# A change to a kernel

A Trainium2 kernel in raw Bass. Each change is traced through the code before it is run; then its result is given, and at the end why.

## The inputs

From the reference program:

~~~python
kernel_name = 'mk_adaln_d4_jaxref_r8_5e1dcc'
~~~

The reference program's inputs, by name, type and shape:

~~~text
L0_attn_hidden_states: float32 [4, 512, 256]
L0_attn_conv_w: float32 [8192, 1, 4]
L0_attn_w_qkv: float32 [256, 8192]
L0_attn_w_z: float32 [256, 4096]
L0_attn_w_b: float32 [256, 32]
L0_attn_w_a: float32 [256, 32]
L0_attn_w_out: float32 [4096, 256]
L0_attn_dt_bias: float32 [32]
L0_attn_A_log: float32 [32]
L0_attn_norm_w: float32 [128]
L0_ffn_gate_w: float32 [16, 256]
L0_ffn_w1: bfloat16 [16, 176, 256]
L0_ffn_w2: bfloat16 [16, 256, 176]
L0_ffn_w3: bfloat16 [16, 176, 256]
L0_ffn_sw1: bfloat16 [352, 256]
L0_ffn_sw2: bfloat16 [256, 352]
L0_ffn_sw3: bfloat16 [352, 256]
L0_c: float32 [4, 256]
L0_wmod: float32 [256, 1536]
L1_attn_wq: float32 [256, 3072]
L1_attn_wkv_a: float32 [256, 128]
L1_attn_kv_norm_w: float32 [64]
L1_attn_wkv_b: float32 [64, 4096]
L1_attn_wo: float32 [2048, 256]
L1_ffn_wq_gate: int32 [704, 256]
L1_ffn_s_gate: float32 [704]
L1_ffn_wq_up: int32 [704, 256]
L1_ffn_s_up: float32 [704]
L1_ffn_wq_down: int32 [256, 704]
L1_ffn_s_down: float32 [256]
L1_c: float32 [4, 256]
L1_wmod: float32 [256, 1536]
L2_attn_Wq_w: float32 [256, 256]
L2_attn_Wq_b: float32 [256]
L2_attn_Wo_w: float32 [256, 256]
L2_attn_Wo_b: float32 [256]
L2_attn_rms_w: float32 [256]
L2_ffn_select_weight: float32 [8, 256, 8]
L2_ffn_select_mean_diff: float32 [8, 256]
L2_ffn_imp_center: float32 [8]
L2_ffn_imp_slope: float32 [8]
L2_ffn_lora_update: float32 [8, 256, 8]
L2_ffn_lora_degen: float32 [8, 256, 8]
L2_ffn_bias_w: float32 [8, 256]
L2_ffn_debias_w: float32 [8, 256]
L2_c: float32 [4, 256]
L2_wmod: float32 [256, 1536]
L3_attn_Wq: float32 [256, 256]
L3_attn_Wk: float32 [256, 256]
L3_attn_Wv: float32 [256, 256]
L3_attn_Wo: float32 [256, 256]
L3_ffn_W1: float32 [1024, 256]
L3_ffn_W2: float32 [256, 1024]
L3_ffn_W3: float32 [1024, 256]
L3_c: float32 [4, 256]
L3_wmod: float32 [256, 1536]
~~~

## The kernel

This version passes the check below. Parts that the changes do not touch are left out, as marked.

~~~python
from contextlib import ExitStack
import numpy as np
import concourse.bass as bass
from concourse import mybir
ALU = mybir.AluOpType
ACT = mybir.ActivationFunctionType
AX_X = mybir.AxisListType.X
F32 = mybir.dt.float32
BF16 = mybir.dt.bfloat16
I32 = mybir.dt.int32
P = 128
NB, S, D = 4, 512, 256
LAYERS = 4
NC = S // P
KD = D // P
HALF = P // 2
NEG = -1.0e30
KH, RPH, DH = 16, 2, 128
# ... lines 19 to 30 left out
def after(eng, sem, count):
    if count > 0:
        eng.wait_ge(sem, count)
# ... lines 34 to 37 left out
class Phase:
    def __init__(self, nc, name):
        self.nc, self.name, self.ctx = nc, name, ExitStack()
        self.sems = []
    def __enter__(self):
        return self
    def sb(self, name, shape, dt=F32):
        return self.ctx.enter_context(self.nc.sbuf_tensor(f"{self.name}_{name}", shape, dt))
    def sem(self, name):
        s = self.ctx.enter_context(self.nc.semaphore(f"{self.name}_{name}"))
        self.sems.append(s)
        return s
    def clear(self):
        ids = sorted(s.num for s in self.sems)
        start = ids[0]
        for a, b in zip(ids, ids[1:] + [None]):
            if b != a + 1:
                self.nc.gpsimd.sem_clear(range(start, a + 1))
                start = b
        self.nc.all_engine_barrier()
    def __exit__(self, *e):
        return self.ctx.__exit__(*e)
class Core:
    def __init__(self, nc, ctx, dram):
        self.nc, self.dram = nc, dram
        sb = lambda n, s, dt=F32: ctx.enter_context(nc.sbuf_tensor(n, s, dt))
# ... lines 64 to 70 stand in the diff
        self.gt = sb("mask_gt", [P, P])
        self.neglt = sb("mask_neglt", [P, P])
        self.causal = sb("mask_causal", [P, P])
        self.blockneg = sb("mask_block", [P, P])
        self.hmask = sb("head_mask", [P, P // DK2])
        self.ident_h = sb("ident_half", [P, P], BF16)
        self.causal_h = sb("mask_causal_half", [P, P], BF16)
        self.blockneg_h = sb("mask_block_half", [P, P], BF16)
        self.ones = sb("ones", [P, P])
# ... lines 80 to 203 stand in the diff
    NT = NB * NC
    with Phase(nc, f"ln{layer}{half}") as ph:
        st = ph.sb("stats", [P, NT, 6])
        mv = ph.sb("mv", [P, NT, 2])
        ve = ph.sb("var_eps", [P, NT])
        rstd = ph.sb("rstd", [P, NT])
        xn = ph.sb("xn", [P, 4, D])
        stats, aggr, vare, rs = ph.sem("stats"), ph.sem("aggr"), ph.sem("vare"), ph.sem("rs")
        normed, turned, kept, gate_in = ph.sem("normed"), ph.sem("turned"), ph.sem("kept"), ph.sem("gate_in")
        with nc.Block() as block:
            fetch = (layer, 1) if half == 0 else (layer + 1, 0)
# ... lines 215 to 221 stand in the diff
                    sp.wait_ge(gate_in, 16)
            @block.vector
            def _(dve):
                for t in range(NT):
                    dve.bn_stats(st[:, t, :], k.x[:, t // NC, t % NC, :]).then_inc(stats, 1)
                for t in range(NT):
                    dve.wait_ge(stats, t + 1)
                    dve.bn_aggr(mv[:, t, :], st[:, t, :]).then_inc(aggr, 1)
                dve.wait_ge(aggr, NT)
# ... lines 231 to 237 left out
            def _(pool):
                pool.wait_ge(vare, 1)
                pool.tensor_tensor(rstd[:, :], ve[:, :], k.nhalf[:, 0:NT], ALU.pow).then_inc(rs, 1)
                if fill:
                    fill(pool)
            @block.tensor
            def _(pe):
                for t in range(NT):
                    b, c = t // NC, t % NC
                    if c == 0:
                        after(pe, kept, KD * (b - 1))
                    pe.wait_ge(normed, t + 1)
                    for f in range(KD):
                        last = pe.transpose(k.bank[2 * f + b % 2][:, c * P:(c + 1) * P], xn[:, t % 4, f * P:(f + 1) * P],
                                            k.ident[:, :])
                    last.then_inc(turned, 1)
            @block.scalar
            def _(act):
                for b in range(NB):
                    act.wait_ge(turned, NC * (b + 1))
                    for f in range(KD):
                        act.activation(k.hT[:, f, b, :], k.bank[2 * f + b % 2][:, :], ACT.Identity,
                                       bias=k.mod[:, layer, 2 * half, f, b:b + 1],
                                       scale=k.mod[:, layer, 2 * half + 1, f, b:b + 1]).then_inc(kept, 1)
        ph.clear()
def add_gated(dve, k, half, b, banks, tmp, tmp_s, out_s, n0):
    for i in range(2):
        g = k.gate[:, half, b, :] if isinstance(b, int) else k.gate[:, half, bass.ds(b, 1), :].rearrange("p o d -> p (o d)")
# ... lines 266 to 272 left out
def finish(k):
    nc = k.nc
    with Phase(nc, "finish") as ph:
        stored = ph.sem("stored")
        with nc.Block() as block:
            @block.sync
            def _(sp):
                sp.dma_start(k.dram["out"].rearrange("b (t p) d -> p b t d", p=P), k.x[:, :, :, :]).then_inc(stored, 16)
                sp.wait_ge(stored, 16)
def delta_gates(k, gates, rates):
    nc, d = k.nc, k.dram
    H = KH * RPH
    with Phase(nc, "gates") as ph:
        w = ph.sb("w", [P, KD, 2 * H])
        rows = ph.sb("rows", [P, 2, H])
# ... lines 288 to 295 left out
        loaded, proj, taken, rate_s = ph.sem("loaded"), ph.sem("proj"), ph.sem("taken"), ph.sem("rate")
        step, expd, sums, exps = ph.sem("step"), ph.sem("expd"), ph.sem("sums"), ph.sem("exps")
        sig, ex_s, turned, row_s, stored = (ph.sem(n) for n in ("sig", "ex", "turned", "row", "stored"))
        flat = lambda t: t[:, :, :, :].rearrange("p h c b -> p (h c b)")
        with nc.Block() as block:
            @block.sync
            def _(sp):
                sp.dma_start(w[:, :, :], d["L0_wba"].rearrange("(k p) n -> p k n", p=P)).then_inc(loaded, 16)
                sp.dma_start(rows[:, 0, :], d["L0_attn_dt_bias"].partition_broadcast(P)).then_inc(loaded, 16)
                sp.dma_start(rows[:, 1, :], d["L0_attn_A_log"].partition_broadcast(P)).then_inc(loaded, 16)
                sp.wait_ge(row_s, 2)
                out = rates.rearrange("k j c (b t) -> (k j c b) t", b=NB)
                sp.dma_start(out[0:4 * P].rearrange("(m p) t -> p m t", p=P), exT[:, :, :]).then_inc(stored, 16)
                sp.dma_start(out[4 * P:], exT[0:RPH * NC * NB, 0, :]).then_inc(stored, 16)
                sp.wait_ge(stored, 32)
            @block.tensor
            def _(pe):
# ... lines 313 to 321 left out
                g = gates[:, :, 0, :, :].rearrange("p h c b -> p h (c b)")
                for i, m in enumerate((k.le, k.gt, k.ones)):
# ... lines 324 to 326 left out
                for m in range(4):
                    last = pe.transpose(k.bank[7][:, m * P:(m + 1) * P], flat(ex)[:, m * P:(m + 1) * P], k.ident[:, :])
                last.then_inc(turned, 1)
            @block.scalar
            def _(act):
                act.wait_ge(loaded, 48)
                act.activation(rate[:, :], rows[:, 1, :], ACT.Exp).then_inc(rate_s, 1)
                act.wait_ge(step, 1)
                act.activation(flat(t1), flat(t0), ACT.Exp).then_inc(expd, 1)
                act.wait_ge(step, 17)
                act.activation(ex[:, :, :, :].rearrange("p h c b -> p h (c b)"),
                               gates[:, :, 0, :, :].rearrange("p h c b -> p h (c b)"), ACT.Exp).then_inc(ex_s, 1)
# ... lines 339 to 343 left out
                act.activation(gates[:, :, 1, :, :], gates[:, :, 1, :, :], ACT.Sigmoid).then_inc(sig, 1)
            @block.vector
            def _(dve):
                for b in range(NB):
                    dve.wait_ge(proj, b + 1)
                    bank = k.bank[b][:, 0:NC * 2 * H].rearrange("p (c h) -> p h c", h=2 * H)
                    dve.tensor_copy(gates[:, :, 1, :, b], bank[:, 0:H, :]).then_inc(taken, 1)
# ... lines 351 to 384 left out
def delta_heads(k):
    with Phase(k.nc, "delta") as ph:
        gates = ph.sb("gates", [P, (KH + 1) * RPH, 5, NC, NB])
# ... lines 388 to 402 left out
def delta_pipeline(k, ph, gates, rates):
    nc, d = k.nc, k.dram
    sb, sem = ph.sb, ph.sem
# ... lines 406 to 443 left out
    bank = k.bank
# ... lines 445 to 466 left out
    def raw(q, n):
# ... lines 468 to 488 left out
    def project(pe, q, n):
        N = count(q, n)
# ... lines 491 to 503 left out
        for kk in range(KD):
# ... lines 505 to 726 left out
    def tap(act, q, n):
        N = count(q, n)
# ... lines 729 to 735 left out
        act.activation(raw(q, n), pj_bank(n), ACT.Copy, scale=taps(n)[:, TAPS - 1:TAPS]).then_inc(s["a_pj"], 1)
    def silu(act, q, n):
        N = count(q, n)
        act.wait_ge(s["v_cv"], N + 1)
        act.activation(raw(q, n), raw(q, n), ACT.Silu).then_inc(s["a_si"], 1)
# ... lines 741 to 754 left out
    def v_scaled(act, t, j):
# ... lines 756 to 761 left out
        for b in range(NB):
            last = act.activation(vs[j][:, b, :], bank[R_BANK[j]][:, b * P:(b + 1) * P], ACT.Copy,
                                  scale=vsc[:, par, c, b:b + 1])
        last.then_inc(h["a_vs"], 1)
    def turned_start(act, t, j):
        act.wait_ge(hs[j]["t_flip"], t + 1)
        act.activation(turn[j][:, CT, :, :], pow_bank(j), ACT.Copy).then_inc(hs[j]["a_ct"], 1)
    def keep_power(act, t, i, j):
        act.wait_ge(s["t_c"], 5 * t + i + 1)
        act.activation(power(i + 1, j)[:, :, :], pow_bank(j), ACT.Copy).then_inc(hs[j]["a_c"], 1)
    def keep_turned(act, t, i, j):
        act.wait_ge(s["t_q"], 5 * t + i + 1)
        act.activation(turn[j][:, CT, :, :], turn_bank(j)[:, :, 1 - T_AT[i], :], ACT.Copy).then_inc(hs[j]["a_ct"], 1)
    def first_block(act, t, j):
        act.wait_ge(s["t_t11"], t + 1)
        act.activation(c_even[j][LO, :, :], turn_bank(j)[LO, :, 0, :], ACT.Copy).then_inc(hs[j]["a_t11"], 1)
# ... lines 778 to 780 left out
        for half in halves:
            last = act.activation(ttb[j][half, :, half], pow_bank(j)[half, :, :], ACT.Copy)
        last.then_inc(hs[j]["a_inv"], 1)
    def left_copy(act, t, j):
        act.wait_ge(s["t_xs"], t + 1)
        act.activation(off[j][HI, :, :], turn_bank(j)[HI, :, 0, :], ACT.Copy).then_inc(hs[j]["a_xs"], 1)
    def corner_copy(act, t, j):
        act.wait_ge(s["t_u12"], t + 1)
        act.activation(ttb[j][LO, :, HI], pow_bank(j)[LO, :, :], ACT.Copy).then_inc(hs[j]["a_u12"], 1)
    def qk_copy(act, t):
        act.wait_ge(s["t_qk"], order(t) + 1)
        for j in HEADS: after(act, hs[j]["p_pt"], t + 1)
        act.activation(qkm[:, :, :], b4(R_BANK[1]), ACT.Copy).then_inc(s["a_qk"], 1)
    def z_copy(act, t, j):
# ... lines 795 to 798 left out
        act.activation(zz[j][:, :, :], b4(R_BANK[j]), ACT.Copy).then_inc(h["a_zs"], 1)
# ... lines 800 to 806 left out
    def y_copy(act, t, j):
# ... lines 808 to 811 left out
        act.activation(ww[j][:, :, :], b4(R_BANK[j]), ACT.Copy).then_inc(hs[j]["a_yt"], 1)
# ... lines 813 to 893 left out
    def convolve(dve, q, n):
        N = count(q, n)
# ... lines 896 to 902 left out
    def norms(dve, q, n):
        N = turned(q, n)
# ... lines 905 to 931 left out
    def kk_mask(dve, t):
        dve.wait_ge(s["t_kk"], order(t) + 1)
        for j in HEADS: after(dve, hs[j]["p_nt"], t + 1)
        dve.tensor_tensor(kkm[:, :, :], b4(R_BANK[0]), mask_bc(k.neglt[:, :], NB), ALU.mult).then_inc(s["v_kk"], 1)
# ... lines 936 to 949 left out
        for half in halves:
# ... lines 951 to 957 left out
        old, new, add = turn[j][:, TS[i], :, :], turn[j][:, TS[i + 1], :, :], turn_bank(j)[:, :, T_AT[i], :]
# ... lines 959 to 1171 left out
        def _(pe):
            pe.wait_ge(s["kq_in"], 32)
            for n in range(V_ITEMS, ITEMS):
                project(pe, -1, n)
            for n in range(2 * NC):
                turn_kq(pe, -1, n)
            kk_prod(pe, -1)
            qk_prod(pe, -1)
        @block.scalar
        def _(act):
            act.wait_ge(s["kq_in"], 32)
            for n in range(V_ITEMS, ITEMS):
                tap(act, -1, n)
                silu(act, -1, n)
            act.wait_ge(s["init_s"], len(zeroed))
            for n in range(2 * NC):
                squares(act, -1, n)
            qk_copy(act, -1)
# ... lines 1190 to 1202 left out
        def _(pool):
            for v in zeroed:
                pool.memset(v[tuple([slice(None)] * len(v.shape))], 0.0).then_inc(s["init_s"], 1)
            pool.memset(kq[:, 1, :, :, S - P:], 0.0)
            pool.memset(gates[:, KH * RPH:, :, :, :], 0.0)
            pool.wait_ge(s["init_s"], len(zeroed))
            next_gates(pool, -1, 0)
            for j in HEADS: injected(pool, -1, j)
            value_scale(pool, -1)
            query_scale(pool, -1)
# ... lines 1213 to 1246 left out
            def _(pe):
                for t in range(STAGES):
                    tensor_stage(pe, t)
            @block.scalar
            def _(act):
                for t in range(STAGES):
                    scalar_stage(act, t)
            @block.vector
            def _(dve):
                for t in range(STAGES):
                    vector_stage(dve, t)
            @block.gpsimd
            def _(pool):
                for t in range(STAGES):
                    pool_stage(pool, t, kh)
# ... lines 1262 to 1264 left out
        def _(pe):
            for j in HEADS: v_turn(pe, 0, j)
            for f in (ks, z_prod, qs, pu):
                for j in HEADS: f(pe, 0, j)
            for j in HEADS: y_turn(pe, 0, j, more=False)
            for j in HEADS: w_out(pe, 0, j)
        @block.scalar
        def _(act):
            for f in (v_scaled, z_copy, mean_sq, y_copy):
                for j in HEADS: f(act, 0, j)
        @block.vector
        def _(dve):
            for f in (rhs, q_state, output):
                for j in HEADS: f(dve, 0, j)
            collect(dve, 0)
        @block.gpsimd
        def _(pool):
            rms(pool, 0)
            for j in HEADS: normed(pool, 0, j)
# ... lines 1284 to 1289 left out
        sl = ph.sb("silu", [P, 2, S])
# ... lines 1291 to 1294 left out
        bank = k.bank
# ... lines 1296 to 1319 left out
            def _(act):
                for n in range(every):
                    m = n % tiles
                    act.wait_ge(up_s, n + 1)
                    after(act, hid_s, n - 1)
                    sc = silu_scale[:, m:m + 1] if silu_scale is not None else 1.0
                    act.activation(sl[:, n % 2, :], bank[n % 2][:, :], ACT.Silu, scale=sc).then_inc(silu_s, 1)
# ... lines 1327 to 1350 left out
        sl = ph.sb("silu", [P, 2, S])
# ... lines 1352 to 1359 left out
        bank = k.bank
# ... lines 1361 to 1433 left out
def experts(k):
# ... lines 1435 to 1437 left out
    with Phase(nc, "moe") as ph:
        w13 = ph.sb("w13", [P, KD, 2, NH0 * P], BF16)
        w2 = ph.sb("w2", [P, NH0, D], BF16)
        spread = ph.sb("spread", [P, NH0 * P], BF16)
        hs = ph.sb("h_split", [P, 3, KD, NB, S], BF16)
        shT = ph.sb("sharesT", [P, NB, S], BF16)
        with Phase(nc, "route") as p2:
# ... lines 1445 to 1454 left out
            loaded, gw_in, cst = (p2.sem(n) for n in ("loaded", "gw_in", "cst"))
# ... lines 1456 to 1460 left out
            part = lambda j, i: hs[:, j, :, 2 * i:2 * i + 2, :].rearrange("p k b n -> p k (b n)")
# ... lines 1462 to 1470 left out
                def _(sp):
                    sp.wait_ge(loaded, 48)
# ... lines 1473 to 1502 left out
                def _(pool):
                    pool.memset(key[:, :, :], -1.0).then_inc(zero, 1)
                    pool.memset(shs[:, :, :], 0.0).then_inc(zero, 1)
                    pool.wait_ge(zero, 2)
                    pool.memset(shs[:, :, 96:97], 1.0).then_inc(zero, 1)
# ... lines 1508 to 1557 left out
        for kk in range(KD):
# ... lines 1559 to 1571 left out
        loaded, made = ph.sem("loaded"), ph.sem("made")
# ... lines 1573 to 1580 left out
            def _(dve):
                dve.wait_ge(loaded, 64)
                dve.tensor_scalar(w[:, :, :, :].rearrange("p k g n -> p (k g n)"), wi[:, :, :, :].rearrange("p k g n -> p (k g n)"),
                                  -128.0, None, ALU.add).then_inc(made, 1)
                dve.tensor_scalar(dw[:, :, :], di[:, :, :], -128.0, None, ALU.add).then_inc(made, 1)
                dve.wait_ge(made, 2)
                dve.tensor_tensor(dw[:, :, :], dw[:, :, :], mask_bc(sd[:, :], NH1), ALU.mult).then_inc(made, 1)
        ph.clear()
        gated_mlp(k, "qmlp_run", NH1, float_up(k, w), dw, silu_scale=su[:, 0, :], up_scale=su[:, 1, :])
def hadamard_mlp(k):
    nc, d = k.nc, k.dram
    with Phase(nc, "hmlp") as ph:
        w = ph.sb("w", [P, KD, 2, HID3])
        dw = ph.sb("dw", [P, NH3, D])
        with Phase(nc, "fwht") as p2:
# ... lines 1596 to 1603 left out
            with nc.Block() as block:
                @block.sync
                def _(sp):
                    sp.wait_ge(up_in, 16)
                @block.vector
                def _(dve):
                    dve.wait_ge(w2_in, 16)
                    for i in range(steps):
                        h = 1 << i
                        src, dst = (va, vb) if i % 2 == 0 else (vb, va)
                        s4 = src[:, :, :].rearrange("p k (n a h) -> p (k n) a h", a=2, h=h)
                        d4 = dst[:, :, :].rearrange("p k (n a h) -> p (k n) a h", a=2, h=h)
                        after(dve, stage, 2 * i)
                        dve.tensor_tensor(d4[:, :, 0, :], s4[:, :, 0, :], s4[:, :, 1, :], ALU.add).then_inc(stage, 1)
                        dve.tensor_tensor(d4[:, :, 1, :], s4[:, :, 0, :], s4[:, :, 1, :], ALU.subtract).then_inc(stage, 1)
                @block.tensor
                def _(pe):
                    pe.wait_ge(stage, 2 * steps)
                    src = va if steps % 2 == 0 else vb
                    for m in range(NH3):
                        for kk in range(KD):
                            last = pe.transpose(k.bank[m // 2][:, (m % 2) * D + kk * P:(m % 2) * D + (kk + 1) * P],
                                                src[:, kk, m * P:(m + 1) * P], k.ident[:, :])
                        if m % 2:
                            last.then_inc(turned, 1)
                @block.scalar
                def _(act):
                    for i in range(NH3 // 2):
                        act.wait_ge(turned, i + 1)
                        act.activation(dw[:, 2 * i:2 * i + 2, :].rearrange("p m n -> p (m n)"), k.bank[i][:, :], ACT.Copy,
                                       scale=HID3 ** -0.5).then_inc(kept, 1)
            p2.clear()
        gated_mlp(k, "hmlp_run", NH3, float_up(k, w), dw)
def attend(k, tag, heads, group, qT, kT, values, oT, blocks=None):
    nc = k.nc
    with Phase(nc, tag) as ph:
# ... lines 1640 to 1654 left out
        bank = k.bank
# ... lines 1656 to 1661 left out
        with nc.Block() as block:
# ... lines 1663 to 1704 left out
            def _(dve):
# ... lines 1706 to 1736 left out
                def scale(h, t):
# ... lines 1738 to 1760 left out
                def _(pool):
                    for h, t in tiles:
                        n = NC * h + t
                        pool.wait_ge(share, n + 1)
                        ev = inner(row(h, t))
                        pool.tensor_tensor(ev, ev, row_bc(bc[:, 1, n % 2, 0:keys(t) // BLOCK], BLOCK), ALU.mult)\
                            .then_inc(scaled, 1)
# ... lines 1768 to 1804 left out
            def _(pe):
                for t in range(NC):
                    for g in range(groups):
                        last = pe.matmul(k.bank[t // 2][:, (t % 2) * D:(t % 2 + 1) * D], oT[:, g, t * P:(t + 1) * P],
                                         wo[:, g, :], start=(g == 0), stop=(g == groups - 1))
                    if t % 2:
                        last.then_inc(done, 1)
# ... lines 1812 to 1824 left out
def latent_attention(k):
    nc, d = k.nc, k.dram
    HG = 2
    with Phase(nc, "mla") as ph:
# ... lines 1829 to 1840 left out
            loaded, q_s, v_s, kept = (p2.sem(n) for n in ("loaded", "q", "v", "kept"))
# ... lines 1842 to 1880 left out
        raw = ph.sb("raw", [P, NC, P])
# ... lines 1882 to 1892 left out
            def _(dve):
                dve.memset(vp[:, :, :, :], 0.0).then_inc(zero, 1)
# ... lines 1895 to 1999 left out
def rotary_prep(k, w, keys, values):
    nc, d = k.nc, k.dram
    G = P // DK2
    with Phase(nc, "rot_prep") as ph:
# ... lines 2004 to 2015 left out
        biased, gated, added, spread = (ph.sem(n) for n in ("biased", "gated", "added", "spread"))
        bank = k.bank
        with nc.Block() as block:
            @block.sync
            def _(sp):
                for b in range(NB):
                    sp.wait_ge(rotated, b + 1)
                    for i in range(HPG):
                        for odd in range(2):
                            dst = keys[32 * i:32 * i + DK2, b * HPG:(b + 1) * HPG, :].rearrange("p (g o) n -> p o g n", o=2)
                            head = HPG * odd + i
                            sp.dma_start(dst[:, odd, :, :], kr[head * DK2:(head + 1) * DK2, b, :, :]).then_inc(spread, 16)
                sp.wait_ge(spread, 16 * 2 * HPG * NB)
# ... lines 2029 to 2063 left out
            def _(act):
                for s in range(NB + 1):
# ... lines 2066 to 2077 left out
                    if s > 0:
# ... lines 2079 to 2090 left out
                        for i in range(2):
                            act.wait_ge(vt, 2 * b + i + 1)
                            act.activation(values[:, b, 2 * i:2 * i + 2, :, 0:DK2].rearrange("p t h n -> p (t h) n"),
                                           bank[2 + i][:, :].rearrange("p (h n) -> p h n", n=DK2), ACT.Copy).then_inc(vts, 1)
            @block.gpsimd
            def _(pool):
                for b in range(NB):
                    pool.wait_ge(sse, b + 1)
                    pool.tensor_tensor(ss[:, 2, b, :], ss[:, 1, b, :], k.nhalf[:, 0:NC], ALU.pow).then_inc(rs, 1)
# ... lines 2100 to 2130 left out
def rotary_attend(k, w, keys, values):
    nc = k.nc
    with Phase(nc, "rot_att") as ph:
# ... lines 2134 to 2136 left out
        raw = ph.sb("weighed", [P, 2, S])
# ... lines 2138 to 2146 left out
        bank = k.bank
# ... lines 2148 to 2173 left out
        with nc.Block() as block:
            @block.tensor
            def _(pe):
                def scores(G, st):
                    for i in range(HPG):
                        after(pe, maxed, nth(G, st, i) - HPG)
                        at = 0
                        rows = keys[32 * i:32 * (i + 1), G, :]
# ... lines 2182 to 2269 left out
            def _(dve):
# ... lines 2271 to 2283 left out
                    dve.scalar_tensor_tensor(own[:, G % 2, :], keys[:, G, :], w["rows"][:, 0:1], ring(("turn", G))[:, :],
                                             ALU.mult, ALU.add).then_inc(shifted, 1)
# ... lines 2286 to 2295 left out
                def add_out(b):
                    for i in range(2):
# ... lines 2298 to 2300 left out
                        dve.tensor_tensor(tmp[:, i, :, :], ring(("out", b, i))[:, :].rearrange("p (t d) -> p t d", t=2),
                                          mask_bc(k.gate[:, 0, b, :], 2), ALU.mult).then_inc(gated, 1)
# ... lines 2303 to 2316 left out
            def _(act):
                def exponent(G, n):
# ... lines 2319 to 2322 left out
                    act.activation(e[:, G % 2 * HPG + i, at:at + width], ring(("exp", G, st, i))[:, 0:width], ACT.Exp,
                                   scale=DK2 ** -0.5).then_inc(expd, 1)
                def take(G):
                    act.wait_ge(weighed, G + 1)
                    after(act, back, G - 1)
                    act.activation(raw[:, G % 2, :], bank[7][:, :], ACT.Copy).then_inc(taken, 1)
                def keep_out(b):
                    after(act, projected, 2 * b)
                    for kk in range(KD):
                        act.wait_ge(turned_out, KD * b + kk + 1)
                        act.activation(oT[:, kk, :], ring(("kept", b, kk))[:, :], ACT.Copy).then_inc(kept, 1)
# ... lines 2334 to 2344 left out
            def _(pool):
                for G in range(NG):
                    for i in range(HPG):
                        pool.wait_ge(expd, nth(G, 1, i))
                        ev = e[:, G % 2 * HPG + i, 0:1024].rearrange("p (a n) -> p a n", a=2)[:, :, 0:P]
                        pool.affine_select(ev, ev, [[0, 2], [1, P]], ALU.is_ge, 0.0, channel_multiplier=-1).then_inc(masked, 1)
                    for i in range(HPG):
                        pool.wait_ge(expd, nth(G, 2, i))
                        ev = e[:, G % 2 * HPG + i, 896:1152].rearrange("p (a n) -> p a n", a=2)
                        pool.affine_select(ev, ev, [[0, 2], [1, P]], ALU.is_ge, 0.0, channel_multiplier=-1).then_inc(masked, 1)
        ph.clear()
def rotary_attention(k):
    nc, d = k.nc, k.dram
    with Phase(nc, "rot") as ph:
# ... lines 2359 to 2362 left out
        loaded, filled = ph.sem("loaded"), ph.sem("filled")
        def loads(sp):
            for n, src in (("wq", "L2_wq"), ("bq", "L2_bq"), ("rms", "L2_rms"), ("wo", "L2_wo"), ("rope", "rope2"),
                           ("rows", "head_rows")):
                sp.dma_start(w[n][tuple([slice(None)] * len(w[n].shape))], d[src]).then_inc(loaded, 16)
            sp.dma_start(w["bo"][:, :], d["L2_attn_Wo_b"].partition_broadcast(P)).then_inc(loaded, 16)
# ... lines 2369 to 2374 left out
            def _(sp):
                sp.wait_ge(loaded, 112)
# ... lines 2377 to 2379 left out
def block_prepare(k, w, keys, queries, values):
    nc = k.nc
    with Phase(nc, "blk_prep") as ph:
        projected, evicted, vproj, vkept = (ph.sem(n) for n in ("projected", "evicted", "vproj", "vkept"))
        bank = k.bank
        with nc.Block() as block:
# ... lines 2386 to 2405 left out
            def _(dve):
                for b in range(NB):
                    for n in range(2 * HPG):
                        dve.wait_ge(projected, 2 * HPG * b + n + 1)
                        if n < HPG:
                            dve.tensor_tensor(keys[:, b * HPG + n, :], bank[n][:, :], w["own"][:, :], ALU.add)\
                                .then_inc(evicted, 1)
                        else:
                            dve.tensor_scalar(queries[:, b * HPG + n - HPG, :], bank[n][:, :], DK2 ** -0.5, None, ALU.mult)\
                                .then_inc(evicted, 1)
            @block.scalar
            def _(act):
                for b in range(NB):
                    for i in range(2):
                        act.wait_ge(vproj, 2 * b + i + 1)
                        act.activation(values[:, b, 2 * i:2 * i + 2, :, :].rearrange("p t h n -> p (t h n)"), bank[i][:, :],
                                       ACT.Copy).then_inc(vkept, 1)
        ph.clear()
def block_attend(k, w, keys, queries, values):
# ... lines 2425 to 2427 left out
    with Phase(nc, "blk_att") as ph:
# ... lines 2429 to 2439 left out
        bank = k.bank
# ... lines 2441 to 2473 left out
        with nc.Block() as block:
# ... lines 2475 to 2566 left out
            def _(dve):
# ... lines 2568 to 2594 left out
                def add_out(b):
                    for i in range(2):
# ... lines 2597 to 2599 left out
                        dve.tensor_tensor(tmp[:, i, :, :], ring(("out", b, i))[:, :].rearrange("p (t d) -> p t d", t=2),
                                          mask_bc(k.gate[:, 0, b, :], 2), ALU.mult).then_inc(gated, 1)
# ... lines 2602 to 2615 left out
            def _(act):
# ... lines 2617 to 2624 left out
                def take(G):
                    act.wait_ge(summed, G + 1)
                    after(act, shared, G - HPG + 1)
                    act.activation(sums[:, G % HPG, :], bank[7][:, :], ACT.Copy).then_inc(taken, 1)
# ... lines 2629 to 2640 left out
            def _(pool):
                def clear_corners(t, done, upto, G, at, n):
                    for i in range(HPG):
                        pool.wait_ge(upto, nth(G, HPG * n + i))
                        ev = t[:, i, at:at + (1024 if n == 1 else 2 * P)].rearrange("p (a n) -> p a n", a=2)[:, :, 0:P]
                        pool.affine_select(ev, ev, [[0, 2], [1, P]], ALU.is_ge, 0.0, channel_multiplier=-1).then_inc(done, 1)
# ... lines 2647 to 2652 left out
def block_attention(k):
    nc, d = k.nc, k.dram
    with Phase(nc, "blk") as ph:
# ... lines 2656 to 2660 left out
        loaded = ph.sem("loaded")
        with Phase(nc, "blk_in") as p2:
            for n, s in (("wkq", [P, KD, 2 * HPG, P]), ("wv", [P, KD, D]), ("own", [P, S])):
                w[n] = p2.sb(n, s)
            def loads(sp):
                for n, src in (("wkq", "L3_wkq"), ("wv", "L3_wv"), ("own", "block_own"), ("seen", "block_seen"),
                               ("wo", "L3_wo"), ("blocks", "block_sums"), ("lift", "block_lift")):
                    sp.dma_start(w[n][tuple([slice(None)] * len(w[n].shape))], d[src]).then_inc(loaded, 16)
                sp.dma_start(w["share"][:, :], d["block_share"].partition_broadcast(P)).then_inc(loaded, 16)
# ... lines 2670 to 2672 left out
                def _(sp):
                    sp.wait_ge(loaded, 128)
# ... lines 2675 to 2677 left out
def low_rank_update(k):
    nc, d = k.nc, k.dram
    N, R = LN_N, LN_N * LN_S
    with Phase(nc, "lora") as ph:
# ... lines 2682 to 2695 left out
        gt = ph.sb("gate", [P, NC, N])
# ... lines 2697 to 2703 left out
        loaded, made = ph.sem("loaded"), ph.sem("made")
        def loads(sp):
            for dst, src in ((wu, "L2_wu"), (md, "L2_md"), (dg, "L2_degen")):
                sp.dma_start(dst[tuple([slice(None)] * len(dst.shape))], d[src]).then_inc(loaded, 16)
            sp.dma_start(mb[:, :, :].rearrange("p n d -> p (n d)"), d["L2_ffn_select_mean_diff"].partition_broadcast(P))\
                .then_inc(loaded, 16)
            sp.dma_start(sl[:, 0, :], d["L2_ffn_imp_slope"].partition_broadcast(P)).then_inc(loaded, 16)
            sp.dma_start(sl[:, 1, :], d["L2_ffn_imp_center"].partition_broadcast(P)).then_inc(loaded, 16)
        layernorm(k, 2, 1, loads)
        with nc.Block() as block:
            @block.vector
            def _(dve):
                dve.memset(neg[:, :], -1.0).then_inc(made, 1)
                dve.memset(key[:, :, :], -1.0).then_inc(made, 1)
                dve.memset(bb[:, :, :], 0.0).then_inc(made, 1)
                dve.wait_ge(loaded, 96)
                for kk in range(KD):
                    dve.tensor_tensor(shared[:, kk, :].rearrange("p (n s) -> p n s", s=LN_S),
                                      wu[:, kk, :].rearrange("p (n s) -> p n s", s=LN_S), row_bc(md[:, kk, :], LN_S), ALU.mult).then_inc(made, 1)
        ph.clear()
        names = "ht tk tok pr df nn ssq sco st sig top keys mark pick bt btc out tmp fin".split()
        with nc.Fori(0, NB) as b:
            with Phase(nc, "lora_run") as p2:
                s = {n: p2.sem(n) for n in names}
                pr_bank = k.bank[2][:, :].rearrange("p (t n) -> p t n", t=NC)
                with nc.Block() as block:
                    @block.tensor
                    def _(pe):
                        pe.wait_ge(s["ht"], 1)
                        for t in range(NC):
                            for kk in range(KD):
                                last = pe.transpose(k.bank[t // 2][:, (t % 2) * D + kk * P:(t % 2) * D + (kk + 1) * P],
                                                    ht[:, kk, t * P:(t + 1) * P], k.ident[:, :])
# ... lines 2737 to 2745 left out
                        for t in range(NC):
                            last = pe.transpose(k.bank[3][:, t * P:(t + 1) * P], bb[:, t, :], k.ident[:, :])
# ... lines 2748 to 2754 left out
                    def _(act):
                        for i in range(2):
                            act.wait_ge(s["tk"], i + 1)
                            act.activation(htok[:, 2 * i:2 * i + 2, :].rearrange("p t d -> p (t d)"), k.bank[i][:, :], ACT.Copy)\
# ... lines 2759 to 2768 left out
                        act.activation(gt[:, :, :], sc[:, :, :], ACT.Sigmoid).then_inc(s["sig"], 1)
                        act.wait_ge(s["bt"], 1)
                        act.activation(bT[:, :, :].rearrange("p t n -> p (t n)"), k.bank[3][:, :], ACT.Copy).then_inc(s["btc"], 1)
                    @block.vector
                    def _(dve):
# ... lines 2774 to 2791 left out
                        for t in range(NC):
                            dve.max(m8[:, t, :], gt[:, t, :]).then_inc(s["top"], 1)
# ... lines 2794 to 2796 left out
                        for t in range(NC):
                            dve.match_replace(mr[:, t, :], key[:, t, :], gt[:, t, :], -2.0).then_inc(s["mark"], 1)
# ... lines 2799 to 2810 left out
                                                     k.bank[4 + i][:, :].rearrange("p (t d) -> p t d", t=2), ALU.mult, ALU.add)\
                                .then_inc(s["fin"], 1)
                        dve.wait_ge(s["fin"], 2)
                        dve.tensor_tensor(y[:, :, :], y[:, :, :], row_bc(m8[:, :, 0], D), ALU.mult).then_inc(s["fin"], 1)
                        dve.wait_ge(s["fin"], 3)
                        dve.tensor_tensor(y[:, :, :], y[:, :, :], htok[:, :, :], ALU.add).then_inc(s["fin"], 1)
                        dve.wait_ge(s["fin"], 4)
                        add_gated(dve, k, 1, b, [y[:, 2 * i:2 * i + 2, :].rearrange("p t d -> p (t d)") for i in range(2)],
                                  tmp, s["tmp"], s["fin"], 0)
# ... lines 2820 to 2827 stand in the diff
        ("a1", lambda k: latent_attention(k)),
        ("f1", lambda k: quantised_mlp(k)),
        ("a2", lambda k: rotary_attention(k)),
        ("f2", lambda k: low_rank_update(k)),
        ("a3", lambda k: block_attention(k)),
        ("f3", lambda k: hadamard_mlp(k)),
    ]
def program(nc, dram, upto=None):
    with ExitStack() as ctx:
        k = Core(nc, ctx, dram)
# ... lines 2838 to 2842 left out
def constants(bf16):
    i, j = np.arange(P)[:, None], np.arange(P)[None, :]
    c = {
        "masks": np.stack([i == j, i <= j, i > j, -1.0 * (i < j), NEG * (j > i),
# ... lines 2847 to 2858 left out
    c["head_mask"] = (i // DK2 == np.arange(P // DK2)[None, :]).astype(np.float32)
# ... lines 2860 to 2865 left out
    scale = f32((DN + DR) ** -0.5)
    c["rope1_q"] = scale * np.stack([np.tile(np.concatenate([-sin, sin], 1).T, (2, 1)), np.tile(cos.T, (4, 1))], 1)
# ... lines 2868 to 2874 left out
    spread = np.zeros((P, NH0 * P), np.float32)
    for part in range(3):
        spread[32 * part:32 * part + EXPERTS] = e == np.arange(EXPERTS)[:, None]
    spread[96:97] = e == EXPERTS
    c["spread"] = spread.astype(bf16)
    return c
def layout(x):
# ... lines 2882 to 2888 left out
    for l in range(4):
        o[f"L{l}_cT"] = t(x[f"L{l}_c"].T)
        o[f"L{l}_wmod"] = x[f"L{l}_wmod"]
# ... lines 2892 to 2956 left out
def kernel(**inputs):
# ... lines 2958 to 2962 left out
    dram = {n[3:]: nc.dram_tensor(n, a.shape, mybir.dt.from_np(a.dtype), kind="ExternalInput").ap()
            for n, a in arrays.items()}
    dram["out"] = nc.dram_tensor("out", (NB, S, D), F32, kind="ExternalOutput").ap()
# ... lines 2966 to 2968 left out
~~~

## The check

Each version is built for the chip and then run in the instruction-level simulator with its race detector on. The run must end, and the outputs must be finite and agree with the reference within bounds. A version can fail by a data race, a semaphore race, a deadlock, NaN or inf, wrong values, a read of memory that it has not written, or a refusal by the build. The simulator fills memory that was never written with NaN and refuses most reads of bytes that still belong to an earlier tile.

## Change 1, to the kernel above

~~~diff
--- before.py
+++ after.py
@@ -64,7 +64,7 @@
         self.x = sb("x_res", [P, NB, NC, D])
         self.gate = sb("gate", [P, 2, NB, D])
         self.mod = sb("mod", [P, LAYERS, 4, KD, NB])
-        self.later = nc.dram_tensor("later_gates", (LAYERS - 1, 2, P, NB, D), F32).ap()
+        self.later = nc.dram_tensor("later_gates", (LAYERS, 2, NB, D), F32).ap()
         self.hT = sb("hT", [P, KD, NB, S])
         self.ident = sb("ident", [P, P])
         self.le = sb("mask_le", [P, P])
@@ -80,124 +80,88 @@
         self.nhalf = sb("nhalf", [P, 2 * NB * NC])
         self.phalf = sb("phalf", [P, NB * NC])
         self.bank = [ctx.enter_context(nc.psum_tensor(f"bank{i}", [P, 512], F32)) for i in range(8)]
-def setup(k):
-    nc, d = k.nc, k.dram
-    with Phase(nc, "setup") as ph:
-        loaded = ph.sem("loaded")
-        consts = ph.sem("consts")
-        with nc.Block() as block:
-            @block.sync
-            def _(sp):
-                sp.dma_start(k.x[:, :, :, :], d["x"].rearrange("b (t p) d -> p b t d", p=P)).then_inc(loaded, 16)
-                for i, m in enumerate((k.ident, k.le, k.gt, k.neglt, k.causal, k.blockneg)):
-                    sp.dma_start(m[:, :], d["masks"][i]).then_inc(loaded, 16)
-                sp.dma_start(k.hmask[:, :], d["head_mask"]).then_inc(loaded, 16)
-                sp.wait_ge(loaded, 16 * 8)
-            @block.vector
-            def _(dve):
-                dve.memset(k.ones[:, :], 1.0).then_inc(consts, 1)
-                dve.memset(k.nhalf[:, :], -0.5).then_inc(consts, 1)
-                dve.memset(k.phalf[:, :], 0.5).then_inc(consts, 1)
-                dve.wait_ge(loaded, 16 * 8)
-                for half, full in ((k.ident_h, k.ident), (k.causal_h, k.causal), (k.blockneg_h, k.blockneg)):
-                    dve.tensor_copy(half[:, :], full[:, :]).then_inc(consts, 1)
-        ph.clear()
-def modulations(k, later):
+def opening(k):
     nc, d = k.nc, k.dram
     with Phase(nc, "mod") as ph:
         cT = ph.sb("cT", [P, LAYERS, KD, NB])
-        w = ph.sb("w", [P, 2, KD, 6 * D])
-        cbc = ph.sb("cbc", [P, LAYERS, KD, NB, P])
-        raw = ph.sb("raw", [P, 4, 2 * D])
-        side = ph.sb("side", [P, 4, 2 * D])
-        gate = ph.sb("gate", [P, 2, 2, NB, D])
-        c_in, silu, spread = ph.sem("c_in"), ph.sem("silu"), ph.sem("spread")
-        w_in, stored = [[ph.sem(f"{n}{i}") for i in range(2)] for n in ("w_in", "stored")]
-        mods, mods_kept = ph.sem("mods"), ph.sem("mods_kept")
-        gates, raw_s, side_s = ph.sem("gates"), ph.sem("raw"), ph.sem("side")
-        size_s, gates_kept = ph.sem("size"), ph.sem("gates_kept")
+        w = ph.sb("w", [P, LAYERS, KD, 6 * D])
+        raw = ph.sb("raw", [P, 2 * D])
+        side = ph.sb("side", [P, 2 * D])
+        gate = ph.sb("gate", [P, 2, D])
+        loaded, consts = ph.sem("loaded"), ph.sem("consts")
+        c_in, silu, w_in = ph.sem("c_in"), ph.sem("silu"), ph.sem("w_in")
+        mods, mods_kept, gates = ph.sem("mods"), ph.sem("mods_kept"), ph.sem("gates")
+        raw_s, side_s, size_s, gates_kept = ph.sem("raw"), ph.sem("side"), ph.sem("size"), ph.sem("gates_kept")
+        stored, gate_in = ph.sem("stored"), ph.sem("gate_in")
         parts = (0, 1, 3, 4)
-        mod_bank = lambda l: k.bank[5 + l % 2]
-        gate_of = lambda l: k.gate if l == 0 else gate[:, l % 2]
+        rows = lambda l: slice(32 * l, 32 * l + NB)
+        flat = lambda t, l: t[rows(l), :, :].rearrange("b g d -> b (g d)")
         with nc.Block() as block:
             @block.sync
             def _(sp):
                 for l in range(LAYERS):
                     sp.dma_start(cT[:, l, :, :], d[f"L{l}_cT"].rearrange("(k p) b -> p k b", p=P)).then_inc(c_in, 16)
                 for l in range(LAYERS):
-                    if l > 1:
-                        sp.wait_ge(gates, 4 * (l - 1))
-                    sp.dma_start(w[:, l % 2, :, :], d[f"L{l}_wmod"].rearrange("(k p) n -> p k n", p=P)).then_inc(w_in[l % 2], 16)
-                for l in range(1, LAYERS):
-                    sp.wait_ge(gates_kept, 4 * (l + 1))
-                    sp.dma_start(later[l - 1].rearrange("g p b d -> p g b d"), gate_of(l)).then_inc(stored[l % 2], 16)
-                sp.wait_ge(stored[0], 16)
-                sp.wait_ge(stored[1], 32)
+                    sp.dma_start(w[:, l, :, :], d[f"L{l}_wmod"].rearrange("(k p) n -> p k n", p=P)).then_inc(w_in, 16)
+                    if l == 0:
+                        sp.dma_start(k.x[:, :, :, :], d["x"].rearrange("b (t p) d -> p b t d", p=P)).then_inc(loaded, 16)
+                for i, m in enumerate((k.ident, k.le, k.gt, k.neglt, k.causal, k.blockneg)):
+                    sp.dma_start(m[:, :], d["masks"][i]).then_inc(loaded, 16)
+                sp.dma_start(k.hmask[:, :], d["head_mask"]).then_inc(loaded, 16)
+                for l in range(LAYERS):
+                    sp.wait_ge(gates_kept, l + 1)
+                    sp.dma_start(k.later[l].rearrange("g b d -> b g d"), gate[rows(l), :, :]).then_inc(stored, 16)
+                sp.wait_ge(stored, 16 * LAYERS)
+                sp.dma_start(k.gate[:, :, :, :].rearrange("p g b d -> p (g b d)"),
+                             k.later[0].rearrange("g b d -> (g b d)").partition_broadcast(P)).then_inc(gate_in, 16)
+                sp.wait_ge(loaded, 16 * 8)
+                sp.wait_ge(gate_in, 16)
             @block.scalar
             def _(act):
                 act.wait_ge(c_in, 16 * LAYERS)
                 act.activation(cT[:, :, :, :], cT[:, :, :, :], ACT.Silu).then_inc(silu, 1)
-                act.wait_ge(silu, 1)
-                def broadcast(l):
-                    for kk in range(KD):
-                        for b in range(NB):
-                            last = act.activation(cbc[:, l, kk, b, :], k.ones[:, :], ACT.Copy,
-                                                  scale=cT[:, l, kk, b:b + 1])
-                    last.then_inc(spread, 1)
-                broadcast(0)
                 for l in range(LAYERS):
-                    if l + 1 < LAYERS:
-                        broadcast(l + 1)
-                    for n in range(4):
-                        act.wait_ge(gates, 4 * l + n + 1)
-                        after(act, gates_kept, 4 * (l - 1) + n + 1)
-                        act.activation(raw[:, n, :], k.bank[1 + n][:, :], ACT.Copy, scale=4.0).then_inc(raw_s, 1)
+                    act.wait_ge(gates, l + 1)
+                    act.activation(raw[rows(l), :], k.bank[1][rows(l), :], ACT.Copy, scale=4.0).then_inc(raw_s, 1)
             @block.tensor
             def _(pe):
+                pe.wait_ge(silu, 1)
                 for l in range(LAYERS):
-                    pe.wait_ge(w_in[l % 2], 16 * (l // 2 + 1))
-                    pe.wait_ge(silu, 1)
-                    after(pe, mods_kept, 4 * (l - 1))
+                    pe.wait_ge(w_in, 16 * (l + 1))
+                    both = lambda kk: w[:, l, kk, :].rearrange("p (g r d) -> p g r d", g=2, r=3)[:, :, 2, :]
+                    for kk in range(KD):
+                        last = pe.matmul(k.bank[1][rows(l), :].rearrange("b (g d) -> b g d", g=2), cT[:, l, kk, :],
+                                         both(kk), start=(kk == 0), stop=(kk == KD - 1))
+                    last.then_inc(gates, 1)
                     for i, part in enumerate(parts):
                         for f in range(KD):
                             for kk in range(KD):
-                                last = pe.matmul(mod_bank(l)[:, (i * KD + f) * NB:(i * KD + f + 1) * NB],
-                                                 w[:, l % 2, kk, part * D + f * P:part * D + (f + 1) * P], cT[:, l, kk, :],
+                                last = pe.matmul(k.bank[4 + l][:, (i * KD + f) * NB:(i * KD + f + 1) * NB],
+                                                 w[:, l, kk, part * D + f * P:part * D + (f + 1) * P], cT[:, l, kk, :],
                                                  start=(kk == 0), stop=(kk == KD - 1))
                     last.then_inc(mods, 1)
-                    pe.wait_ge(spread, l + 1)
-                    for g, part in enumerate((2, 5)):
-                        for b in range(NB):
-                            n = 2 * g + b // 2
-                            if b % 2 == 0:
-                                after(pe, raw_s, 4 * (l - 1) + n + 1)
-                            for kk in range(KD):
-                                last = pe.matmul(k.bank[1 + n][:, (b % 2) * D:(b % 2 + 1) * D],
-                                                 cbc[:, l, kk, b, :], w[:, l % 2, kk, part * D:(part + 1) * D],
-                                                 start=(kk == 0), stop=(kk == KD - 1))
-                            if b % 2:
-                                last.then_inc(gates, 1)
             @block.vector
             def _(dve):
+                dve.memset(k.ones[:, :], 1.0).then_inc(consts, 1)
+                dve.memset(k.nhalf[:, :], -0.5).then_inc(consts, 1)
+                dve.memset(k.phalf[:, :], 0.5).then_inc(consts, 1)
                 for l in range(LAYERS):
+                    dve.wait_ge(raw_s, l + 1)
+                    dve.tensor_scalar(side[rows(l), :], raw[rows(l), :], 0.0, -0.5, ALU.is_ge, ALU.add).then_inc(side_s, 1)
+                    dve.wait_ge(side_s, l + 1)
+                    dve.tensor_tensor(raw[rows(l), :], raw[rows(l), :], side[rows(l), :], ALU.mult).then_inc(size_s, 1)
+                    dve.wait_ge(size_s, l + 1)
+                    dve.scalar_tensor_tensor(flat(gate, l), raw[rows(l), :], 0.5, side[rows(l), :], ALU.max, ALU.mult)\
+                        .then_inc(gates_kept, 1)
                     dve.wait_ge(mods, l + 1)
                     n = KD * NB
                     for i in range(4):
                         dve.tensor_scalar(k.mod[:, l, i, :, :].rearrange("p k b -> p (k b)"),
-                                          mod_bank(l)[:, i * n:(i + 1) * n], float(i % 2), None, ALU.add)\
+                                          k.bank[4 + l][:, i * n:(i + 1) * n], float(i % 2), None, ALU.add)\
                             .then_inc(mods_kept, 1)
-                    if l > 2:
-                        dve.wait_ge(stored[l % 2], 16)
-                    for n in range(4):
-                        dve.wait_ge(raw_s, 4 * l + n + 1)
-                        after(dve, gates_kept, 4 * (l - 1) + n + 1)
-                        dve.tensor_scalar(side[:, n, :], raw[:, n, :], 0.0, -0.5, ALU.is_ge, ALU.add).then_inc(side_s, 1)
-                        dve.wait_ge(side_s, 4 * l + n + 1)
-                        dve.tensor_tensor(raw[:, n, :], raw[:, n, :], side[:, n, :], ALU.mult).then_inc(size_s, 1)
-                        dve.wait_ge(size_s, 4 * l + n + 1)
-                        out = gate_of(l)[:, n // 2, 2 * (n % 2):2 * (n % 2) + 2, :].rearrange("p b d -> p (b d)")
-                        dve.scalar_tensor_tensor(out, raw[:, n, :], 0.5, side[:, n, :], ALU.max, ALU.mult)\
-                            .then_inc(gates_kept, 1)
+                dve.wait_ge(loaded, 16 * 8)
+                for half, full in ((k.ident_h, k.ident), (k.causal_h, k.causal), (k.blockneg_h, k.blockneg)):
+                    dve.tensor_copy(half[:, :], full[:, :]).then_inc(consts, 1)
         ph.clear()
 def layernorm(k, layer, half, loads=None, fill=None):
     nc = k.nc
@@ -215,7 +179,8 @@
             @block.sync
             def _(sp):
                 if 0 < fetch[0] < LAYERS:
-                    sp.dma_start(k.gate[:, fetch[1], :, :], k.later[fetch[0] - 1, fetch[1]]).then_inc(gate_in, 16)
+                    sp.dma_start(k.gate[:, fetch[1], :, :].rearrange("p b d -> p (b d)"),
+                                 k.later[fetch[0], fetch[1]].rearrange("b d -> (b d)").partition_broadcast(P)).then_inc(gate_in, 16)
                 if loads:
                     loads(sp)
                 if 0 < fetch[0] < LAYERS:
@@ -2820,8 +2785,7 @@
                 p2.clear()
 def stages():
     return [
-        ("setup", lambda k: setup(k)),
-        ("mods", lambda k: modulations(k, k.later)),
+        ("opening", lambda k: opening(k)),
         ("ln00", lambda k: layernorm(k, 0, 0)),
         ("a0", lambda k: delta_heads(k)),
         ("f0", lambda k: experts(k)),
~~~

### Trace

**Step 1. The hunks.**
- `Core.later` shrinks from `(LAYERS - 1, 2, P, NB, D)` to `(LAYERS, 2, NB, D)` in DRAM.
- `setup` and `modulations` merge into `opening`. There is one `w` buffer of four layers, `raw`/`side`/`gate` sit on partitions 32l..32l+3, gate products go to bank 1 and modulation products to banks 4 to 7. `cbc`, the spread copies and the paired `w_in`/`stored` semaphores go.
- `layernorm` reads `k.later[fetch[0], fetch[1]]` through a partition broadcast.
- `stages` lists `opening` in place of two stages.

**Step 2. The new `later` layout.** The store is `k.later[l].rearrange("g b d -> b g d")` from `gate[rows(l), :, :]`. Both sides are [4, 2, 256], and row b of the SBUF side is partition 32l+b. The load `k.later[0]` flattens to 2048 values against `k.gate` viewed as [128, 2048], order g, b, d on both sides. The load follows `sp.wait_ge(stored, 16 * LAYERS)`, the full total of four DMAs, so all rows have landed. In `layernorm`, layer 0 half 0 gives fetch (0, 1), which is skipped; the opening load has already filled both halves for layer 0. Layer 0 half 1 fetches (1, 0), and later[1] is now layer 1. The last, (4, 0), is skipped. Index and shape agree.

**Step 3. The gate matmul.** `both(kk)` views 1536 columns as g=2, r=3, d=256 and takes r=2, hence parts 2 and 5, the parts of the removed code. The stationary operand is `cT[:, l, kk, :]`, [128, 4]; the moving one is 128 by 512; the output is four partitions by 512 fp32, one bank exactly. The start partitions are 0, 32, 64 and 96, which the Trainium skill's TensorE page lists as legal column tiles. Each layer has its own pair of kk matmuls with start on the first.

Could the start of layer 1 wipe layer 0? The PSUM page confines the clear to the quadrants written, and layer 0's group is finished anyway.

**Step 4. Bank 1 shared by PE and ACT.** ACT reads `k.bank[1][rows(0), :]` after `gates` 1, while PE may write rows 32..35 of the same bank. Does that collide? The PSUM page measures different quadrants of one bank as clean. The bytes are disjoint too. No collision follows.

**Step 5. The modulation banks.** Layers 0 to 3 use banks 4, 5, 6 and 7, 32 columns each, written once. DVE waits `mods` l+1 before reading bank 4+l, and PE never returns to it. The eight column groups in a bank run one after another, each completed before the next start. The dropped wait on `mods_kept` guarded bank reuse, which no longer exists.

**Step 6. The DVE chain.** Per layer: `raw_s` l+1, then side, wait `side_s`, then raw times side, wait `size_s`, then max 0.5 times side. The arithmetic is that of the removed code. Both SBUF inputs start at partition 32l, so they share a quadrant. `raw[rows(l)]` is written once by ACT and rewritten by DVE after `raw_s`. The store waits `gates_kept` l+1, and the final product is the only instruction that increments it. Unwritten partitions of `raw` are never read.

**Step 7. Constants and x.** `loaded` collects x, six masks and the head mask: 8 × 16 = 128. DVE and SP both wait 128, the full total. `c_in` is waited at 64 for four loads. The half-precision copies follow the DVE wait. The removed `cbc` was the only reader of `k.ones` here. `silu` is waited by PE before `cT` is read.

**Step 8. Space and progress.** `w` grows by 24576 B per partition, while `cbc` (16384) and most of `raw`, `side` and `gate` go, so the phase shrinks. SP issues the loads of `cT`, `w`, x and the masks before waiting on `gates_kept`; PE needs only loads and `silu`; ACT needs `gates`; DVE needs `raw_s` and `mods`. There is no cycle.

**Step 9. The `w` loads and `w_in`.** SP issues, with no wait between them, four DMAs into `w[:, l, :, :]`, each `.then_inc(w_in, 16)`, all on one semaphore. PE waits `pe.wait_ge(w_in, 16 * (l + 1))` and then reads `w[:, l, ...]`. For l=0 the wait is for 16, yet the increments that may reach it come from any of the four loads. Each load spreads over engines that finish independently, each posting +1. If fifteen engines have finished load 0 and one of them has also finished load 1, the count is 16 while one engine's share of load 0 is missing. Then `both(0)` for layer 0 reads bytes still in flight. For l=1 (32) and l=2 (48) the same holds; only l=3 waits for the total of 64.

Does the queue order the loads? The DMA page says completion is not FIFO per issuing engine, and describes this very case of two in-flight DMAs sharing one semaphore, with stale data observed. Does any other line hold load l+1 back until load l is consumed? The removed code had `sp.wait_ge(gates, 4 * (l - 1))` plus `w_in[l % 2]`: load 2 was issued only after PE had passed its wait for load 0, and loads 0 and 1 used different semaphores. Both protections are gone. Nothing closes this.

**Step 10. Other shared DMA semaphores.** `c_in`, `loaded` and `stored` are each waited only at their totals, and `gate_in` has a single DMA. `w_in` alone has partial waits.

**Step 11. Weighing.** Layout, arithmetic, banks, space and progress hold. One fault stands: `w_in` at 16, 32 and 48 can be met by increments of different, unordered loads. The forecast is a semaphore race on the first PE wait for layer 0; a data race on `w` is the consequence of the same fault. The remaining doubt is whether the detector treats loads of one queue as ordered.

Verdict before the run: it fails with a semaphore race (chance of passing: 21 in 100).

### Result

The version failed with a semaphore race.

~~~text
SemaphoreRace: PE (I-96) waits for semaphore $104 mod_w_in >= 16, which can be met by SP (I-56) (incremented it to 16) and also by SP (I-60) (incremented it to 64): on hardware the wait may pass after either.
~~~

## Trying a fix

Step 9 found this fault. PE's `mod_w_in >= 16` is the layer 0 wait; SP's I-56, to 16, is load 0, and I-60, to 64, is load 3. The repair gives each of the four unordered loads its own count, keeping all four in flight as the change intends.

~~~diff
--- before.py
+++ after.py
@@ -90,5 +90,6 @@
         gate = ph.sb("gate", [P, 2, D])
         loaded, consts = ph.sem("loaded"), ph.sem("consts")
-        c_in, silu, w_in = ph.sem("c_in"), ph.sem("silu"), ph.sem("w_in")
+        c_in, silu = ph.sem("c_in"), ph.sem("silu")
+        w_in = [ph.sem(f"w_in{l}") for l in range(LAYERS)]
         mods, mods_kept, gates = ph.sem("mods"), ph.sem("mods_kept"), ph.sem("gates")
         raw_s, side_s, size_s, gates_kept = ph.sem("raw"), ph.sem("side"), ph.sem("size"), ph.sem("gates_kept")
@@ -103,5 +104,5 @@
                     sp.dma_start(cT[:, l, :, :], d[f"L{l}_cT"].rearrange("(k p) b -> p k b", p=P)).then_inc(c_in, 16)
                 for l in range(LAYERS):
-                    sp.dma_start(w[:, l, :, :], d[f"L{l}_wmod"].rearrange("(k p) n -> p k n", p=P)).then_inc(w_in, 16)
+                    sp.dma_start(w[:, l, :, :], d[f"L{l}_wmod"].rearrange("(k p) n -> p k n", p=P)).then_inc(w_in[l], 16)
                     if l == 0:
                         sp.dma_start(k.x[:, :, :, :], d["x"].rearrange("b (t p) d -> p b t d", p=P)).then_inc(loaded, 16)
@@ -128,5 +129,5 @@
                 pe.wait_ge(silu, 1)
                 for l in range(LAYERS):
-                    pe.wait_ge(w_in, 16 * (l + 1))
+                    pe.wait_ge(w_in[l], 16)
                     both = lambda kk: w[:, l, kk, :].rearrange("p (g r d) -> p g r d", g=2, r=3)[:, :, 2, :]
                     for kk in range(KD):
~~~

Each `w_in[l]` receives one DMA, and PE waits for its full 16 before reading `w[:, l, ...]`, so another load cannot meet the wait. The phase takes three more semaphores, released with it; `clear` gathers them from `self.sems`. No SBUF space or progress order changes. The other DMA semaphores are waited at totals. A hidden fault remains possible in the untested parts: bank 1 shared by quadrant, and the new DRAM broadcast. Chance of passing: 86 in 100.

The patched version passed the check.

The run confirms that with a semaphore for each load the race is gone and nothing behind it fails the check; the patched version was not run on a chip. The patch cures the fault: each wait asks for all that one load can give. It costs three more semaphores and gives up neither the overlap of the four loads nor any other part of the change. A wait for the total of 64 before PE reads layer 0 would also have closed the race, so a count for each load is not the only repair. The printed lines of `opening` show no other wait below a shared DMA total.

## Why change 1 failed

The deciding rule is on the Trainium skill's DMA page: DMAs issued from one engine need not complete in order, and a wait on a semaphore shared by DMAs in flight can pass before the earlier one has landed. Before the change, `w_in[l % 2]` separated neighbouring loads, and `sp.wait_ge(gates, 4 * (l - 1))` held loads 2 and 3 back. A chip could be harmed: PE could multiply bytes of `w[:, 0, ...]` that have not arrived.

The trace in hindsight. Step 9 decided it, with the right cause. The space sums of step 8 hold: `gate` shrinks from 16384 to 2048 bytes per partition and `raw` and `side` from 8192 to 2048 each, but `w` grows from 24576 to 49152 and `cbc` was 4 × 2 × 4 × 128 × 4 = 16384, so the phase shrinks as step 8 says. The result settles the doubt left in step 11 for this wait: the checker does not take the increments of these loads on `w_in` as ordered, though they are issued on one queue. The trace named no second, separate fault, and the patched version supports its closing of the other places in the simulator only.

To carry over. When a change turns several DMA loads loose at once on one semaphore, check every wait below the full total: it needs its own semaphore per load in flight, or a wait that holds the next load back, or it must be raised to the full total.
